# A change to a kernel

A Trainium2 kernel in Tile. Each change is traced through the code before it is run; then its result is given, and at the end why.

## The inputs

From the reference program:

~~~python
kernel_name = 'mk_cond_resid_d2_seqx_r4_52c477'
_drawn_inputs = setup_inputs
def setup_inputs(seed: int=0):
    np.random.seed(seed)
    _w = jnp.asarray
    def _rec_inputs():
        import jax
        import jax.numpy as jnp
        _rk = jax.random.key(seed)
        x = -0.000125 + 0.9999 * jax.random.normal(jax.random.fold_in(_rk, 1), (8, 256, 1024), jnp.float32)
        _lenS = 256 - jax.random.randint(jax.random.fold_in(_rk, 7), (8,), 0, max(1, 256 // 4) + 1, jnp.int32)
        _lenS2 = 256 - jax.random.randint(jax.random.fold_in(_rk, 8), (8,), 0, max(1, 256 // 4) + 1, jnp.int32)
        itok_B_0_7 = jax.random.randint(jax.random.fold_in(_rk, 11), (8,), 0, 8, jnp.int32)
        itok_B_0_15 = jax.random.randint(jax.random.fold_in(_rk, 12), (8,), 0, 16, jnp.int32)
        return (x, itok_B_0_7, itok_B_0_15)
    x, itok_B_0_7, itok_B_0_15 = _rec_inputs()
    def _L0_cond_setup():
        import jax, jax.numpy as jnp
        import numpy as np
        TOP_K = 2
        LANG_BIAS = 5.0
        SCALING = 32.0 / 16.0
        LANGUAGE_PAD_ID = -1
        key = jax.random.key(seed)
        ks = jax.random.split(key, 6)
        B, T, D, O, E, R = (4, 512, 1024, 1024, 8, 16)
        x = jax.random.normal(ks[0], (B, T, D), dtype=jnp.float32)
        language_ids = jax.random.randint(ks[1], (B,), 0, E).astype(jnp.int64)
        W = jax.random.normal(ks[2], (O, D), dtype=jnp.float32) * (1.0 / np.sqrt(D))
        Wr = jax.random.normal(ks[3], (E, D), dtype=jnp.float32) * (1.0 / np.sqrt(D))
        A = jax.random.normal(ks[4], (E, R, D), dtype=jnp.float32) * (1.0 / np.sqrt(D))
        Bm = jax.random.normal(ks[5], (O, R), dtype=jnp.float32) * 0.0
        Bm = jnp.broadcast_to(Bm, (E, O, R)) + jax.random.normal(ks[5], (E, O, R), dtype=jnp.float32) * 0.02
        return {'x': x, 'language_ids': language_ids, 'W': W, 'Wr': Wr, 'A': A, 'B': Bm}
    _L0_cond_all = _L0_cond_setup()
    _L0_cond_in = {k: v for k, v in _L0_cond_all.items() if k in ('W', 'Wr', 'A', 'B')}
    del _L0_cond_all
    def _L1_cond_setup():
        import jax, jax.numpy as jnp
        import numpy as np
        MAX_LORAS = 16
        IN, OUT = (1024, 1024)
        B, S = (8, 512)
        key = jax.random.key(seed)
        k1, k2, k3 = jax.random.split(key, 3)
        x = jax.random.normal(k1, (B, S, IN), dtype=jnp.float32)
        adapter_ids = jax.random.randint(k2, (B,), 0, MAX_LORAS)
        weight = jax.random.normal(k3, (MAX_LORAS, OUT, IN), dtype=jnp.float32) * 0.02
        return {'x': x, 'adapter_ids': adapter_ids, 'weight': weight}
    _L1_cond_all = _L1_cond_setup()
    _L1_cond_in = {k: v for k, v in _L1_cond_all.items() if k in ('weight',)}
    del _L1_cond_all
    return {'x': x, 'itok_B_0_7': itok_B_0_7, 'itok_B_0_15': itok_B_0_15, 'L0_cond_W': _L0_cond_in['W'], 'L0_cond_Wr': _L0_cond_in['Wr'], 'L0_cond_A': _L0_cond_in['A'], 'L0_cond_B': _L0_cond_in['B'], 'L1_cond_weight': _L1_cond_in['weight']}
def setup_inputs(seed=0):
    import zlib
    import numpy as np
    out = dict(_drawn_inputs(seed))
    spreads = {}
    factors = {'L0_cond_Wr': 4.977}
    for name, (base, spread) in spreads.items():
        noise = np.random.default_rng([zlib.crc32(name.encode()), seed]).standard_normal(out[name].shape)
        drawn = base * np.exp(spread * noise) if base else spread * noise
        out[name] = jnp.asarray(drawn.astype(out[name].dtype))
    for name, factor in factors.items():
        out[name] = (out[name] * factor).astype(out[name].dtype)
    return out
~~~

## The kernel

This version passes the check below.

~~~python
from contextlib import ExitStack
import concourse.bass as bass
import concourse.tile as tile
from concourse import mybir
from concourse.bass import ts
from concourse.masks import make_identity
from concourse._compat import with_exitstack
F32 = mybir.dt.float32
I32 = mybir.dt.int32
AF = mybir.ActivationFunctionType
ALU = mybir.AluOpType
AX = mybir.AxisListType
PSUM = bass.MemoryType.PSUM
P = 128
NE = 8
LANG_BIAS = 5.0
SCALING = 2.0
NEG = -3.0e38
WARM = 6
@with_exitstack
def kernel_body(
    ctx: ExitStack,
    tc: tile.TileContext,
    xT: bass.AP,
    lang: bass.AP,
    adapt: bass.AP,
    w11T: bass.AP,
    wT: bass.AP,
    awT: bass.AP,
    bT: bass.AP,
    w1: bass.AP,
    out: bass.AP,
):
    nc = tc.nc
    D = O = 1024
    E = NE
    ER = awT.shape[2] - E
    EA = ER + E
    R = ER // E
    NB = lang.shape[1]
    NAD = w1.shape[0]
    S = 256
    KC = D // P
    KH = KC // 2
    TH = NB * S // 2
    TQ = TH // 2
    OG = O // 2
    OQ = OG // 2
    C = TH // P
    CQ = C // 2
    SH = S // 2
    const = ctx.enter_context(tc.tile_pool(name="const", bufs=1))
    blocks = ctx.enter_context(tc.tile_pool(name="blocks", bufs=1))
    sub1 = ctx.enter_context(tc.tile_pool(name="sub1", bufs=1))
    sub2 = ctx.enter_context(tc.tile_pool(name="sub2", bufs=2))
    sub3 = ctx.enter_context(tc.tile_pool(name="sub3", bufs=1))
    psum = ctx.enter_context(tc.tile_pool(name="psum", bufs=1, space=PSUM))
    IJ = ("11", "12", "21", "22")
    xb = {ij: blocks.tile([P, KH, TH], F32, name=f"x{ij}") for ij in IJ}
    yb = {ij: blocks.tile([P, KH, TH], F32, name=f"y{ij}") for ij in IJ}
    wb = {ij: blocks.tile([P, KH, OG], F32, name=f"w{ij}") for ij in IJ}
    def flat(blk):
        return blk.rearrange("p k n -> p (k n)")
    def pair(name, n):
        return psum.tile([P, 2, TQ], F32, name=name, tag=f"pair{n}")
    def single(name, n):
        return psum.tile([P, TQ], F32, name=name, tag=f"single{n}")
    def halves(pair_):
        return [pair_[:, v, :] for v in range(2)]
    def singles(name):
        return [single(f"{name}{v}", v) for v in range(2)]
    role = [0, 1, 2]
    def roles(name):
        a, x, b = role
        role[:] = [x, b, a]
        return lambda which: pair(f"{which}_{name}", dict(A=a, X=x, B=b)[which])
    def yq(ij):
        return flat(yb[ij]).rearrange("p (q m n) -> p q m n", q=4, m=2)
    def xk(k, j, c):
        return xb[f"{k // KH + 1}{j+1}"][:, k % KH, c * TQ : (c + 1) * TQ]
    aw_sb = flat(yb["12"])[:, : KC * EA].rearrange("p (k e) -> p k e", k=KC)
    hT = [flat(yb["22"])[:, j * C * ER : (j + 1) * C * ER].rearrange("p (c e) -> p c e", c=C) for j in range(2)]
    QS = P // 4
    squares = [flat(yb["22"])[:, (2 + j) * C * ER : (3 + j) * C * ER] for j in range(2)]
    small = {}
    def rtile(shape, tag):
        if tag not in small:
            n = 1
            for s in shape[1:]:
                n *= s
            at = small.get(None, KC * EA)
            small[None] = at + n
            t = flat(yb["12"])[:, at : at + n]
            small[tag] = t if len(shape) == 2 else t.rearrange("p (c e) -> p c e", c=shape[1])
        return small[tag]
    b_sb = const.tile([ER, O], F32, name="b_sb")
    ids = const.tile([1, 2, NB], I32, name="ids")
    def load_x(queue, i, j, c, k0, k1):
        queue.dma_start(
            xb[f"{i+1}{j+1}"][:, k0:k1, c * TQ : (c + 1) * TQ], xT[i, j, c, k0:k1].rearrange("k p n -> p k n")
        )
    def load_w(i, j):
        nc.sync.dma_start(wb[f"{i+1}{j+1}"], wT[2 * i + j - 1])
    def load_w11(queue, h, k0, k1):
        queue.dma_start(
            wb["11"][:, k0:k1, h * OQ : (h + 1) * OQ], w11T[h, k0:k1].rearrange("k p n -> p k n")
        )
    def load_aw(queue, k0, k1):
        queue.dma_start(aw_sb[:, k0:k1, :], awT[k0:k1].rearrange("k p e -> p k e"))
    load_w11(nc.scalar, 0, 2, 3)
    load_x(nc.sync, 0, 0, 0, 2, 3)
    load_aw(nc.scalar, 2, 4)
    load_x(nc.sync, 0, 0, 0, 3, 4)
    load_w11(nc.scalar, 0, 3, 4)
    load_x(nc.sync, 0, 0, 0, 0, 1)
    load_w11(nc.scalar, 0, 0, 2)
    load_x(nc.sync, 0, 0, 0, 1, 2)
    load_aw(nc.scalar, 0, 2)
    load_w11(nc.sync, 1, 0, 4)
    load_x(nc.sync, 0, 0, 1, 0, 2)
    load_x(nc.sync, 0, 0, 1, 2, 4)
    load_aw(nc.sync, 4, 8)
    load_x(nc.sync, 1, 0, 0, 0, 4)
    load_x(nc.sync, 1, 0, 1, 0, 4)
    load_x(nc.sync, 0, 1, 0, 0, 4)
    load_x(nc.sync, 1, 1, 0, 0, 4)
    load_x(nc.sync, 0, 1, 1, 0, 4)
    load_x(nc.sync, 1, 1, 1, 0, 4)
    load_w(0, 1)
    nc.sync.dma_start(b_sb, bT)
    load_w(1, 1)
    load_w(1, 0)
    ident = const.tile([P, P], F32, name="ident")
    make_identity(nc, ident)
    desc_i = const.tile([P, E], I32, name="desc_i")
    nc.gpsimd.iota(desc_i, pattern=[[-1, E]], base=E, channel_multiplier=0)
    ecol_i = const.tile([P, E], I32, name="ecol_i")
    nc.gpsimd.iota(ecol_i, pattern=[[1, E]], base=0, channel_multiplier=0)
    desc = const.tile([P, E], F32, name="desc")
    nc.vector.tensor_copy(desc, desc_i)
    ecol = const.tile([P, E], F32, name="ecol")
    nc.vector.tensor_copy(ecol, ecol_i)
    nc.gpsimd.dma_start(ids[:, 0, :], lang)
    nc.gpsimd.dma_start(ids[:, 1, :], adapt)
    ids_f = const.tile([1, 2 * NB], F32, name="ids_f")
    bias = const.tile([P, NB, E], F32, name="bias")
    aid_i = const.tile([1, NB], I32, name="aid_i")
    ones = const.tile([1, P], F32, name="ones")
    nc.vector.memset(ones, 1.0)
    def use_ids(wide):
        nc.vector.tensor_tensor(
            bias,
            wide.unsqueeze(2).to_broadcast([P, NB, E]),
            ecol.unsqueeze(1).to_broadcast([P, NB, E]),
            ALU.is_equal,
        )
        nc.vector.tensor_scalar(bias, bias, LANG_BIAS, None, ALU.mult)
    def use_adapter_ids():
        nc.vector.tensor_copy(ids_f, ids.rearrange("o t b -> o (t b)"))
        wrap = const.tile([1, NB], F32, name="wrap")
        nc.vector.tensor_scalar(wrap, ids_f[:, NB:], 0.0, float(NAD), ALU.is_lt, ALU.mult)
        nc.vector.tensor_tensor(wrap, ids_f[:, NB:], wrap, ALU.add)
        nc.vector.tensor_scalar(aid_i, wrap, 0.0, float(NAD - 1), ALU.max, ALU.min)
    def copy(out_, x, scale=1.0):
        if scale == 1.0:
            nc.scalar.copy(out_, x)
        else:
            nc.scalar.activation(out_, x, AF.Copy, scale=scale)
    def tt(out_, x, y, op):
        nc.vector.tensor_tensor(out_, x, y, op)
    def add(out_, x, y):
        tt(out_, x, y, ALU.add)
    def minus(out_, x, y):
        tt(out_, x, y, ALU.subtract)
    def add_identity(blk, k0=0, k1=KH):
        d = bass.AP(blk.tensor, blk.offset + k0 * (OG + P), [blk.ap[0], [OG + P, k1 - k0], [1, P]])
        add(d, d, ident.unsqueeze(1).to_broadcast([P, k1 - k0, P]))
    hg = [const.tile([ER, 4, C, QS], F32, name=f"hg{j}") for j in range(2)]
    lg = [rtile([P, C, E], f"lg{j}") for j in range(2)]
    gate8 = {}
    projected = {}
    def project(j, c, banks=None, some=range(KC), first=True, last=True):
        if first:
            projected[j, c] = banks
        ps = projected[j, c]
        for k in some:
            for r in range(CQ):
                v, u = divmod(r, 2)
                nc.tensor.matmul(
                    ps[v][:, u * EA : (u + 1) * EA],
                    lhsT=xk(k, j, c)[:, ts(r, P)],
                    rhs=aw_sb[:, k, :],
                    start=(first and k == some[0] and u == 0),
                    stop=(last and k == some[-1]),
                    skip_group_check=True,
                )
    def take(j, c):
        ps = projected[j, c]
        b0 = (2 * j + c) * (CQ // 2)
        for v in range(2):
            two = slice(c * CQ + 2 * v, c * CQ + 2 * v + 2)
            h = ps[v][:, : 2 * EA].rearrange("p (u e) -> p u e", u=2)
            add(lg[j][:, two, :], h[:, :, ER:], bias[:, b0 + v, :].unsqueeze(1).to_broadcast([P, 2, E]))
            nc.scalar.copy(hT[j][:, two, :], h[:, :, :ER])
    def first_max(src, j, n):
        m = rtile([P, C], f"m{n}")
        place = rtile([P, C, E], f"place{n}")
        first = rtile([P, C], f"first{n}")
        hot = rtile([P, C, E], f"hot{n}")
        wide = [P, C, E]
        return m, hot, [
            lambda: nc.vector.tensor_reduce(m, src, AX.X, ALU.max),
            lambda: tt(place, src, m.unsqueeze(2).to_broadcast(wide), ALU.is_equal),
            lambda: tt(place, place, desc.unsqueeze(1).to_broadcast(wide), ALU.mult),
            lambda: nc.vector.tensor_reduce(first, place, AX.X, ALU.max),
            lambda: tt(hot, place, first.unsqueeze(2).to_broadcast(wide), ALU.is_equal),
        ]
    def gating(j):
        m1, hot1, ops1 = first_max(lg[j], j, 1)
        rest = rtile([P, C, E], "rest")
        m2, hot2, ops2 = first_max(rest, j, 2)
        dm = rtile([P, C], "dm")
        ex = rtile([P, C], "ex")
        den = rtile([P, C], "den")
        g1 = rtile([P, C], "g1")
        g2 = rtile([P, C], "g2")
        wide = [P, C, E]
        def onto_h():
            h = hT[j].rearrange("p c (e r) -> p (c e) r", r=R)
            g = hot1.rearrange("p c e -> p (c e)").unsqueeze(2).to_broadcast([P, C * E, R])
            tt(h, h, g, ALU.mult)
        ops = ops1 + [
            lambda: nc.vector.scalar_tensor_tensor(rest, hot1, NEG, lg[j], ALU.mult, ALU.add)
        ] + ops2 + [
            lambda: minus(dm, m2, m1),
            lambda: nc.scalar.activation(ex, dm, AF.Exp),
            lambda: nc.vector.tensor_scalar(den, ex, 1.0, None, ALU.add),
            lambda: nc.vector.reciprocal(g1, den),
            lambda: nc.vector.tensor_scalar(g1, g1, -SCALING if j else SCALING, None, ALU.mult),
            lambda: tt(g2, g1, ex, ALU.mult),
            lambda: tt(hot1, hot1, g1.unsqueeze(2).to_broadcast(wide), ALU.mult),
            lambda: tt(hot2, hot2, g2.unsqueeze(2).to_broadcast(wide), ALU.mult),
            lambda: add(hot1, hot1, hot2),
        ]
        return [(0.26, f) for f in ops] + [(us(2 * TQ), onto_h), (us(2 * TQ), lambda: turn(j))]
    def turn(j):
        nc.vector.transpose(squares[j], hT[j].rearrange("p n (b r) -> p b n r", b=4))
        v = squares[j].rearrange("p (b n) -> p b n", b=4)
        for a in range(4):
            for b in range(4):
                to = hg[j][b * QS : (b + 1) * QS, a].rearrange("p n q -> p (n q)")
                if a != b:
                    nc.sync.dma_start(to, v[a * QS : (a + 1) * QS, b])
                else:
                    nc.gpsimd.tensor_copy(to, v[a * QS : (a + 1) * QS, b])
    def turned(j, c):
        return hg[j][:, :, c * CQ : (c + 1) * CQ, :].rearrange("p a n q -> p n a q")
    bdiff = const.tile([ER, OG + 3 * OQ], F32, name="bdiff")
    def b_differences():
        minus(bdiff[:, :OG], b_sb[:, :OG], b_sb[:, OG:])
        for n, x in enumerate((b_sb[:, :OG], b_sb[:, OG:], bdiff[:, :OG])):
            minus(bdiff[:, OG + n * OQ : OG + (n + 1) * OQ], x[:, :OQ], x[:, OQ:])
    def b_part(rows):
        x = (b_sb[:, :OG], b_sb[:, OG:], bdiff[:, :OG])[rows]
        return x[:, :OQ], x[:, OQ:], bdiff[:, OG + rows * OQ : OG + (rows + 1) * OQ]
    now = {"pe": 0.0, "dve": 0.0}
    events = {}
    queue = []
    done = {}
    hold = [""]
    def us(n):
        return (n + 66) / 960
    def vec(t, fn, key=None):
        fn()
        now["dve"] += t
        done[key] = events[key] = now["dve"] + 0.1
    def event(name, later=0.0):
        events[name] = now["pe"] + later
    def free(q):
        return max((events[w] for w in q[1]), default=0.0) if all(w in events for w in q[1]) else None
    def ahead(until):
        while now["dve"] < until:
            may = [
                (t, i)
                for i, t in enumerate(map(free, queue))
                if t is not None and t < until and queue[i][2][0] in (hold[0] or queue[i][2][0])
            ]
            ready = [i for t, i in may if t <= now["dve"]]
            if ready:
                t, _, key, fn = queue.pop(ready[0])
                vec(t, fn, key)
            elif may:
                now["dve"] = min(may)[0]
            else:
                return
    def force(key):
        if key not in done:
            n = [q[2] for q in queue].index(key)
            for q in [q for q in queue[: n + 1] if free(q) is not None]:
                queue.remove(q)
                now["dve"] = max(now["dve"], free(q))
                vec(q[0], q[3], q[2])
        assert key in done, key
        now["pe"] = max(now["pe"], done[key] + 0.1)
    def after(t, fn, key=None):
        ahead(now["pe"])
        now["dve"] = max(now["dve"], now["pe"] + 0.2)
        vec(t, fn, key)
    def block_sums(fn, out_, x, y, n, what=(), name=None):
        w = KH // n
        cut = lambda t, c: t[:, c * w : (c + 1) * w, :]
        size = out_.shape[2] * w
        return [
            (us(size), what, f"{name}{c}", lambda c=c: fn(cut(out_, c), cut(x, c), cut(y, c))) for c in range(n)
        ]
    def w_sum(fn, out_, x, y, what=(), name=None):
        return block_sums(fn, wb[out_], wb[x], wb[y], 2, what, name)
    def negate_w(out_, x):
        for c in (0, 2):
            copy(wb[out_][:, c : c + 2], wb[x][:, c : c + 2], -1.0)
    def add_w(out_, x):
        for c in (0, 2):
            nc.gpsimd.dma_start(wb[out_][:, c : c + 2], wb[x][:, c : c + 2], accum_op=ALU.add)
    subs = {}
    NQ = TQ // 2
    spare = lambda at, n: flat(xb["11"])[:, at : at + n]
    def third(key, leaf, lhs, rhs, place, what):
        ra = lambda i, j: lhs()[:, j, ts(i, P)]
        rb = lambda i, j: rhs()[:, i, ts(j, NQ)]
        n0, n1 = slice(0, NQ), slice(NQ, TQ)
        t, own = {}, {}
        at = {"r13": 0, "r2": P, "r4": 2 * P, "q13": 3 * P, "q2": 3 * P + NQ, "q4": 3 * P + 2 * NQ}
        me = f"{key}:L{leaf}"
        def op(name, tag, fn, x, y, what):
            width = P if name[0] == "r" else NQ
            def run():
                if place == 0:
                    t[name] = sub3.tile([P, width], F32, name=f"{name}_{key}{leaf}", tag=tag)
                elif place == 3:
                    t[name] = flat(yb["12"])[:, 2048 + at[tag] : 2048 + at[tag] + width]
                else:
                    t[name] = spare(1536 + (place - 1) * 1152 + at[tag], width)
                fn(t[name], *(t[v] if isinstance(v, str) else v() for v in (x, y)))
            return us(width), what, f"{me}.{name}", run
        A, B = (lambda i, j: lambda: ra(i, j)), (lambda i, j: lambda: rb(i, j))
        ops = [
            op("r1", "r13", add, A(1, 0), A(1, 1), what),
            op("q1", "q13", minus, B(0, 1), B(0, 0), what),
            op("r2", "r2", minus, "r1", A(0, 0), what),
            op("q2", "q2", minus, B(1, 1), "q1", what),
            op("r4", "r4", minus, A(0, 1), "r2", what),
            op("q4", "q4", minus, B(1, 0), "q2", what),
        ]
        ops3 = [
            op("r3", "r13", minus, A(0, 0), A(1, 0), (f"{me}.5", f"{me}.r2")),
            op("q3", "q13", minus, B(1, 1), B(0, 1), (f"{me}.5", f"{me}.q2")),
        ]
        def piece(n, acc=None, banks=None, fresh=False):
            if n in (1, 5):
                own[n] = (single(f"P{n}_{key}{leaf}", n // 5) if banks is None else banks[n // 5])[:, n0]
            for x in {3: ("r4",), 4: ("q4",), 5: ("r1", "q1"), 6: ("r2", "q2", "P1"), 7: ("r3", "q3", "P6")}.get(n, ()):
                force(f"{me}.{x}")
            out_, l, r = {
                1: lambda: (own[1], ra(0, 0), rb(0, 0)),
                2: lambda: (acc[:, 0, n0], ra(0, 1), rb(1, 0)),
                3: lambda: (acc[:, 0, n1], t["r4"], rb(1, 1)),
                4: lambda: (acc[:, 1, n0], ra(1, 1), t["q4"]),
                5: lambda: (own[5], t["r1"], t["q1"]),
                6: lambda: (own[1], t["r2"], t["q2"]),
                7: lambda: (own[1], t["r3"], t["q3"]),
            }[n]()
            nc.tensor.matmul(out_, lhsT=l, rhs=r, start=(n in (1, 5) or fresh and n in (2, 4)), stop=True, skip_group_check=True)
            now["pe"] += 0.432
            event(f"{me}.{n}", 0.2)
        def take(n, dest, base=None, sub=False):
            cut = lambda v: {1: v[:, 0, n0], 6: v[:, 0, n1], 5: v[:, :, n1]}[n]
            if n == 7:
                cut = lambda v: v[:, 1, :].rearrange("p (j n) -> p j n", j=2)
            src = own[5 if n == 5 else 1]
            if n in (5, 7):
                src = src.unsqueeze(1).to_broadcast([P, 2, NQ])
            evict(NQ if n in (1, 6) else TQ, cut(dest), src, None if base is None else cut(base), f"{me}.P{n}", sub)
        return ops, ops3, piece, take
    def make_subs(key, w, x, leaves=(), what=(), last=(), place=0, early=False):
        before = (f"{last}:P7",) if last else ()
        leaf2 = what + ((f"{last}:L2.7",) if last else ())
        def a(i, j):
            return wb[w][:, 2 * j : 2 * j + 2, i * OQ : (i + 1) * OQ]
        def b(i, j):
            return xb[x][:, 2 * i : 2 * i + 2, j * TQ : (j + 1) * TQ]
        t = {}
        def op(name, fn, x, y, what):
            pool = sub2 if name[1] == "2" else sub1
            width = OQ if name[0] == "s" else TQ
            def run():
                if place and name[1] == "1":
                    at = 0 if name[0] == "s" else 512
                    t[name] = spare(at, 2 * width).rearrange("p (k n) -> p k n", k=2)
                else:
                    t[name] = pool.tile([P, 2, width], F32, name=f"{name}_{key}", tag=name)
                fn(t[name], *(t[v] if isinstance(v, str) else v for v in (x, y)))
            return us(2 * width), what, f"{key}.{name}", run
        late = [
            (us(2 * OQ), (f"{key}:P6",), f"{key}.s4", lambda: minus(t["s2"], a(0, 1), t["s2"])),
            (us(2 * TQ), (f"{key}:P6",), f"{key}.t4", lambda: minus(t["t2"], b(1, 0), t["t2"])),
        ]
        deep = {}
        if 2 in leaves:
            deep[2] = third(key, 2, lambda: a(0, 1), lambda: b(1, 0), 0, leaf2)
        if 3 in leaves:
            deep[3] = third(key, 3, lambda: t["s2"], lambda: b(1, 1), 1, (f"{key}:P6",))
        if 4 in leaves:
            deep[4] = third(key, 4, lambda: a(1, 1), lambda: t["t2"], 3 if early else 2, (f"{key}:P6",))
        subs[key] = (a, b, t, late, deep)
        return [
            op("s1", add, a(1, 0), a(1, 1), what),
            op("t1", minus, b(0, 1), b(0, 0), what),
            op("s2", minus, "s1", a(0, 0), what),
            op("t2", minus, b(1, 1), "t1", what),
        ] + (deep[2][0] if 2 in leaves else []) + [
            op("s3", minus, a(0, 0), a(1, 0), what + before),
            op("t3", minus, b(1, 1), b(0, 1), what + before),
        ]
    def evict(n, dest, acc, base=None, key=None, sub=False):
        if base is None:
            copy(dest, acc, -1.0 if sub else 1.0)
            done[key] = now["pe"] + us(n) + 0.2
        else:
            after(us(n), lambda: minus(dest, base, acc) if sub else add(dest, acc, base), key)
    def multiply(up=None, tokens=None):
        def mm(acc, lhs, rhs, first=False, rows=None, c=0, part=(0, 1), ms=(0, 1)):
            steps = [(lhs[:, k, ts(m, P)], rhs[:, k, :], m) for k in part for m in ms] if part else []
            if up is not None and rows is not None:
                steps += [(up[rows][:, ts(m, P)], turned(tokens, c), m) for m in ms]
            for i, (l, r, m) in enumerate(steps):
                nc.tensor.matmul(
                    acc[:, m, :],
                    lhsT=l,
                    rhs=r,
                    start=(first and i < len(ms)),
                    stop=(i >= len(steps) - len(ms)),
                    skip_group_check=True,
                )
                now["pe"] += 0.859
        return mm
    def opening(key, dest):
        idle = pair("idle", 2)
        for i in range(WARM):
            nc.tensor.matmul(idle[:, 0, :P], lhsT=ident, rhs=ident, start=True, stop=True)
        mm = multiply()
        ops = make_subs(key, "11", "11")
        sums_of = [ops[i][3] for i in range(6)]
        a, b, t, late, _ = subs.pop(key)
        X = pair(f"X_{key}", 0)
        A = pair(f"A_{key}", 1)
        add_identity(wb["11"], 0, 2)
        mm(X, a(0, 1), b(1, 0), True, part=(0,))
        project(0, 0, singles("ps_h_0_0"), (2,), last=False)
        mm(X, a(0, 1), b(1, 0), part=(1,))
        nc.scalar.copy(dest[:, 0], X)
        project(0, 0, None, (3,), False, False)
        mm(A, a(0, 0), b(0, 0), True, part=(0,))
        project(0, 0, None, (0,), False, False)
        mm(A, a(0, 0), b(0, 0), part=(1,))
        project(0, 0, None, (1,), False, False)
        use_adapter_ids()
        add_identity(wb["11"], 2, 4)
        for f in sums_of[:4]:
            f()
        q1, q2, q3 = (dest[:, q] for q in (1, 2, 3))
        ops, ops3, piece, out = third(key, 5, lambda: t["s1"], lambda: t["t1"], 0, ())
        for o in ops[:2]:
            vec(o[0], o[3], o[2])
        add(dest[:, 0], A, dest[:, 0])
        wide = pair("ids_wide", 2)[:, 0, :NB]
        nc.tensor.matmul(wide, lhsT=ones, rhs=ids_f[:, :NB], start=True, stop=True)
        use_ids(wide)
        own = halves(pair(f"P5_{key}", 0))
        B = pair(f"B_{key}", 2)
        def both(n):
            out(n, q3)
            out(n, q1)
        def add_B(q):
            for m, n in ((0, 2 * NQ), (1, NQ)):
                add(q[:, m, :n], B[:, m, :n], q[:, m, :n])
        piece(1, banks=own)
        piece(5, banks=own)
        both(1)
        mm(A, t["s2"], t["t2"])
        event(f"{key}:P6")
        for o in ops[2:]:
            vec(o[0], o[3], o[2])
        for f in sums_of[4:]:
            f()
        for o in ops3:
            vec(o[0], o[3], o[2])
        late[0][3]()
        next_leaf = third(key, 3, lambda: t["s2"], lambda: b(1, 1), 3, ())
        for o in next_leaf[0]:
            vec(o[0], o[3], o[2])
        late[1][3]()
        piece(6)
        both(6)
        for n in (2, 3, 4):
            piece(n, B, fresh=True)
        project(0, 0, None, (KH,), False, False)
        piece(7)
        both(7)
        add(q1, A, q1)
        for q in (q3, q1):
            out(5, q, q)
        add_B(q3)
        project(0, 0, None, range(KH + 1, KC), False)
        take(0, 0)
        ops, ops3, piece, out = next_leaf
        mm(A, t["s3"], t["t3"])
        add(dest[:, 3], A, dest[:, 3])
        quarter = halves(pair("ps_h_0_1", 0))
        chunk = lambda k: project(0, 1, quarter, (k,), k == 0, k == KC - 1)
        chunk(0)
        piece(1)
        out(1, q1, q1)
        piece(5)
        for o in ops3:
            vec(o[0], o[3], o[2])
        chunk(1)
        piece(6)
        out(6, q1, q1)
        next_leaf = third(key, 4, lambda: a(1, 1), lambda: t["t2"], 0, ())
        for o in next_leaf[0]:
            vec(o[0], o[3], o[2])
        chunk(2)
        for n in (2, 3, 4):
            piece(n, B)
        chunk(3)
        piece(7)
        out(7, q1, q1)
        last_out = out
        ops, ops3, piece, out = next_leaf
        last_out(5, q1, q1)
        add_B(q1)
        chunk(4)
        chunk(5)
        piece(1)
        out(1, q2)
        piece(5)
        for o in ops3:
            vec(o[0], o[3], o[2])
        chunk(6)
        piece(6)
        out(6, q2)
        for n in (2, 3, 4):
            piece(n, A)
        chunk(7)
        piece(7)
        out(7, q2)
        add_identity(wb["22"])
        negate_w("21", "21")
        b_differences()
        out(5, q2, q2)
        add(q2, A, q2)
    def product(key, base, dest, lora=None, tokens=None, sub=False, joined=None):
        a, b, t, late, deep = subs.pop(key)
        mm = multiply(dict(zip("01d", b_part(lora))) if lora is not None else None, tokens)
        new = roles(key)
        old = [base[:, q] if base is not None else None for q in range(4)]
        at = [dest[:, q] for q in range(4)]
        def need(*names):
            for n in names:
                force(f"{key}.{n}")
        def put(q, acc, more=False, name=None):
            evict(2 * TQ, at[q], acc, at[q] if more else old[q], f"{key}.{name}", sub)
        def join(q):
            if joined is not None:
                y, x = joined
                nc.gpsimd.dma_start(y[:, q], x[:, q], accum_op=ALU.add)
                events[f"{key}:join{q}"] = now["dve"] + 8.0
        own = list(deep[2][1]) if 2 in deep else []
        own += late[:1] + (deep[3][0] if 3 in deep else []) + late[1:] + (deep[4][0] if 4 in deep else [])
        own += (deep[3][1] if 3 in deep else []) + (deep[4][1] if 4 in deep else [])
        rest = list(queue)
        queue[:] = [q for q in rest if q[2].startswith(key)] + own + [q for q in rest if not q[2].startswith(key)]
        A = new("A")
        mm(A, a(0, 0), b(0, 0), True)
        X = new("X")
        nc.scalar.copy(X, A)
        if 2 in deep:
            _, _, piece, take = deep[2]
            B = new("B")
            if key == "2":
                need("s1", "t1")
                mm(B, t["s1"], t["t1"], True, ms=(0,))
            piece(1)
            take(1, at[0], old[0], sub)
            up_late = key in ("2", "5")
            if key != "2":
                need("s1", "t1")
                mm(B, t["s1"], t["t1"], True, None if up_late else "1", 1, ms=(0,))
            piece(5)
            need("s2", "t2")
            mm(A, t["s2"], t["t2"])
            event(f"{key}:P6", 0.2)
            put(1, A, name="A6")
            piece(6)
            take(6, at[0], old[0], sub)
            mm(B, t["s1"], t["t1"], True, "1", 1, ms=(1,))
            if up_late:
                mm(B, None, None, False, "1", 1, part=(), ms=(0,))
            put(3, B, name="B5")
            for n in (2, 3, 4):
                piece(n, X)
            mm(X, None, None, False, "0", 0, part=())
            piece(7)
            take(7, at[0], old[0], sub)
            take(5, at[0], at[0], sub)
            put(0, X, True, "X2")
        else:
            B = new("B")
            need("s1", "t1")
            mm(B, t["s1"], t["t1"], True, "1", 1)
            put(3, B, name="B5")
            need("s2", "t2")
            mm(A, t["s2"], t["t2"])
            event(f"{key}:P6", 0.2)
            put(1, A, name="A6")
            mm(X, a(0, 1), b(1, 0), False, "0", 0)
            put(0, X, name="X2")
        join(0)
        need("s3", "t3", "A6")
        mm(A, t["s3"], t["t3"])
        event(f"{key}:P7", 0.2)
        put(3, A, True, "A7")
        join(3)
        if 4 in deep:
            _, _, piece4, take4 = deep[4]
            piece4(1)
            take4(1, at[2], old[2], sub)
        if 3 in deep:
            hold[0] = key
            _, _, piece, take = deep[3]
            force(f"{key}.X2")
            piece(1, banks=halves(X))
            take(1, at[1], at[1], sub)
            force(f"{key}.B5")
            mm(B, None, None, False, "d", 1, part=())
            piece(5, banks=halves(X))
            if 4 in deep:
                piece4(5)
            piece(6)
            take(6, at[1], at[1], sub)
            if 4 in deep:
                piece4(6)
                take4(6, at[2], old[2], sub)
            for n in (2, 3, 4):
                piece(n, B)
            piece(7)
            take(7, at[1], at[1], sub)
            take(5, at[1], at[1], sub)
            if 4 in deep:
                force(f"{key}.A7")
                mm(A, None, None, False, "1", 0, part=())
        elif 4 in deep:
            need("s4", "B5")
            mm(B, t["s2"], b(1, 1), False, "d", 1, ms=(0,))
            piece4(5)
            mm(B, t["s2"], b(1, 1), False, "d", 1, ms=(1,))
            piece4(6)
            take4(6, at[2], old[2], sub)
        else:
            need("s4", "B5")
            mm(B, t["s2"], b(1, 1), False, "d", 1)
        put(1, B, True, "B3")
        join(1)
        if 4 in deep:
            if 3 not in deep:
                force(f"{key}.A7")
                mm(A, None, None, False, "1", 0, part=())
            for n in (2, 3, 4):
                piece4(n, A)
            piece4(7)
            take4(7, at[2], old[2], sub)
            take4(5, at[2], at[2], sub)
            put(2, A, True, "A4")
        else:
            need("t4", "A7")
            mm(A, a(1, 1), t["t2"], False, "1", 0)
            put(2, A, name="A4")
        join(2)
        hold[0] = ""
        ahead(now["pe"])
    todo = []
    def pump(place, last=7):
        share = sum(t[0] for t in todo) / (last - place + 1)
        i = 0
        while i < len(todo) and (share > 0.3 or place == last):
            if todo[i][1] > place:
                i += 1
                continue
            t, _, fn = todo.pop(i)
            fn()
            share -= t
    def pieces(fn, out_, x, y, n):
        return [(t, 0, f) for t, _, _, f in block_sums(fn, out_, x, y, n)]
    half_of = lambda ij, i: flat(xb[ij])[:, i * KH * OG : (i + 1) * KH * OG].rearrange(
        "p (k n) -> p k n", k=KH
    )
    rawset = [
        {"12": half_of("12", 0), "22": half_of("12", 1), "11": wb["12"], "21": wb["11"], "t": wb["21"]},
        {"12": half_of("21", 0), "11": half_of("21", 1), "22": half_of("22", 0), "21": half_of("22", 1), "t": wb["22"]},
    ]
    s_last = []
    syset = [
        [lambda i=i: spare(i * 512, 512) for i in range(3)] + [lambda: s_last[0]],
        [lambda i=i: spare(1536 + i * 512, 512) for i in range(4)],
    ]
    sums, adapter = {}, {}
    order = [b for b in range(NB // 2, NB)] + [b for b in range(NB // 2)]
    def load_w1(u, *which):
        if u >= NB:
            return
        if u not in adapter:
            b = order[u]
            adapter[u] = nc.sync.value_load(aid_i[0:1, b : b + 1], min_val=0, max_val=NAD - 1)
        for ij in which:
            i, g = int(ij[0]) - 1, int(ij[1]) - 1
            nc.sync.dma_start(
                rawset[u % 2][ij], w1[bass.ds(adapter[u], 1), g, i].rearrange("a p k n -> p (a k) n")
            )
    def prep_w1(u, first):
        v = rawset[u % 2]
        return (
            [(0.69, first, lambda: add_identity(v["11"])), (0.69, first, lambda: add_identity(v["22"]))]
            + [(t[0], first, t[2]) for t in pieces(minus, v["12"], v["12"], v["11"], 2)]
            + [(t[0], first, t[2]) for t in pieces(minus, v["t"], v["22"], v["12"], 2)]
        )
    def yhalf(b):
        j, r = divmod(b, NB // 2)
        c, s = divmod(r, 2)
        def half(i, k):
            v = yq(f"{k+1}{j+1}").rearrange("p (r c) m n -> p r c m n", c=2)[:, :, c]
            return v[:, :, :, s * S + i * SH : s * S + (i + 1) * SH]
        return half
    def prep_y(u):
        half = yhalf(order[u])
        if not s_last:
            s_last.append(sub1.tile([P, 512], F32, name="s_last", tag="s3"))
        sums[u] = [t().rearrange("p (r m n) -> p r m n", r=2, m=2) for t in syset[u % 2]]
        s1, s2, s3, s4 = sums[u]
        return [
            (0.69, 0, lambda: add(s1, half(1, 0), half(1, 1))),
            (0.69, 0, lambda: minus(s2, s1, half(0, 0))),
            (0.69, 0, lambda: minus(s3, half(0, 0), half(1, 0))),
            (0.69, 0, lambda: minus(s4, half(0, 1), s2)),
        ]
    def adapt(u):
        b = order[u]
        half = yhalf(b)
        s1, s2, s3, s4 = sums[u]
        w = rawset[u % 2]
        accs = {}
        new = roles(f"1_{u}")
        def mm(name, lhs, rhs, first=False):
            if first:
                accs[name] = new(name)[:, 0, :]
            for k in range(KH):
                nc.tensor.matmul(
                    accs[name],
                    lhsT=lhs[:, k // 2, k % 2, :],
                    rhs=rhs[:, k, :],
                    start=(first and k == 0),
                    stop=(k == KH - 1),
                    skip_group_check=True,
                )
            return accs[name]
        def store(i, o0=0, o1=O, queue=nc.sync):
            r = b * S + i * SH
            queue.dma_start(out[r : r + SH, o0:o1], z[i][:, o0:o1])
        z = [
            pool.tile([P, O], F32, name=f"z_{u}_{i}", tag=tag)
            for i, (pool, tag) in enumerate(((sub1, "t1"), (sub1, "t3")) if u % 2 else ((sub2, "t2"), (sub2, "t2")))
        ]
        c11, c12, c21, c22 = (z[i][:, ts(j, OG)] for i in range(2) for j in range(2))
        if u + 1 == NB:
            adapt_last(half, sums[u], w, z, mm, store)
            return
        neg = b >= NB // 2
        join = minus if neg else add
        def onto(dest, acc):
            join(dest, dest, acc)
        def first(dest, acc):
            copy(dest, acc, -1.0 if neg else 1.0)
        first(c11, mm("A", half(0, 0), w["11"], True))
        for t in pieces(minus, w["11"], w["t"], w["11"], 2):
            t[2]()
        pump(1)
        first(c22, mm("B", s1, w["12"], True))
        load_w1(u + 2, "12")
        pump(2)
        first(c12, mm("A", s2, w["t"]))
        for t in pieces(minus, w["t"], w["21"], w["t"], 2):
            t[2]()
        pump(3)
        onto(c11, mm("X", half(0, 1), w["21"], True))
        load_w1(u + 2, "21")
        pump(4)
        onto(c22, mm("A", s3, w["11"]))
        load_w1(u + 2, "11")
        pump(5)
        onto(c12, mm("B", s4, w["22"]))
        store(0)
        load_w1(u + 2, "22")
        pump(6)
        first(c21, mm("A", half(1, 1), w["t"]))
        store(1)
        pump(7)
    def adapt_last(half, sy, w, z, mm, store):
        s1, s2, s3, s4 = sy
        m = OG // 2
        accs = [t[:, :m] for t in singles("A_last")]
        c11, c12, c21, c22 = (z[i][:, ts(j, OG)] for i in range(2) for j in range(2))
        def in_two(lhs, rhs, first=False):
            for v, acc in enumerate(accs):
                for k in range(KH):
                    nc.tensor.matmul(
                        acc,
                        lhsT=lhs[:, k // 2, k % 2, :],
                        rhs=rhs[:, k, ts(v, m)],
                        start=(first and k == 0),
                        stop=(k == KH - 1),
                        skip_group_check=True,
                    )
                yield ts(v, m), acc
        for o, acc in in_two(half(0, 0), w["11"], True):
            copy(c11[:, o], acc)
        for t in pieces(minus, w["11"], w["t"], w["11"], 2):
            t[2]()
        copy(c22, mm("B", s1, w["12"], True))
        for o, acc in in_two(s2, w["t"]):
            copy(c12[:, o], acc)
        for t in pieces(minus, w["t"], w["21"], w["t"], 2):
            t[2]()
        add(c11, mm("X", half(0, 1), w["21"], True), c11)
        for o, acc in in_two(s3, w["11"]):
            add(c22[:, o], acc, c22[:, o])
        store(1, OG, O)
        add(c12, mm("B", s4, w["22"]), c12)
        store(0)
        ends = in_two(half(1, 1), w["t"])
        o, acc = next(ends)
        nc.vector.tensor_copy(c21[:, o], acc)
        store(1, 0, m)
        o, acc = next(ends)
        nc.scalar.copy(c21[:, o], acc)
        store(1, m, OG, nc.scalar)
    ctx.enter_context(tc.manual_schedule())
    y11, y12, y21, y22 = (yq(ij) for ij in IJ)
    def run(ops):
        for o in ops:
            vec(o[0], o[3], o[2])
    def add_x(out_, x, k0=0, k1=KH):
        nc.gpsimd.dma_start(xb[out_][:, k0:k1], xb[x][:, k0:k1], accum_op=ALU.add)
    def add_raw(out_, i, j):
        for c in range(2):
            nc.gpsimd.dma_start(
                xb[out_][:, :, c * TQ : (c + 1) * TQ], xT[i, j, c].rearrange("k p n -> p k n"), accum_op=ALU.add
            )
    def raw(out_, i, j):
        for c in range(2):
            nc.sync.dma_start(xb[out_][:, :, c * TQ : (c + 1) * TQ], xT[i, j, c].rearrange("k p n -> p k n"))
    opening("1", y21)
    add_w("21", "22")
    add_w("11", "21")
    done.clear()
    now["pe"], now["dve"] = 0.0, 6.0
    event("S2", 16.0)
    after(0.4, lambda: take(0, 1))
    for i, (t, f) in enumerate(gating(0)):
        vec(t, f, "gates0")
    project(1, 0, halves(pair("ps_h_1_0", 2)))
    now["pe"] += 7.5
    subs2 = make_subs("2", "12", "21", (2, 4), early=True)
    run(subs2[:2])
    after(0.4, lambda: take(1, 0))
    run(subs2[2:])
    project(1, 1, singles("ps_h_1_1"))
    now["pe"] += 7.5
    force("gates0")
    after(0.4, lambda: take(1, 1))
    landed = const.tile([ER, 4], F32, name="landed")
    nc.gpsimd.tensor_copy(landed, hg[0][:, :, 0, 0])
    for k in (0, 2):
        add_x("12", "11", k, k + 2)
    event("T1", 17.0)
    for k in (0, 2):
        add_x("22", "12", k, k + 2)
    event("T2", 30.0)
    queue += [(t, (), f"gate{i}", f) for i, (t, f) in enumerate(gating(1))]
    queue += make_subs("5", "21", "12", (2, 3, 4), ("T1",), "2", 1)
    product("2", y21, y11, 0, 0)
    negate_w("12", "12")
    add_w("12", "11")
    event("S4", 10.0)
    raw("21", 0, 1)
    add_raw("21", 1, 1)
    event("T3", 30.0)
    queue += make_subs("6", "11", "22", (2, 4), ("T2", "S2"), "5", 0)
    product("5", None, y22, 1, 1)
    negate_w("21", "22")
    add_w("21", "11")
    event("S3", 10.0)
    raw("12", 1, 1)
    event("x22", 14.0)
    queue += make_subs("3", "12", "12", (2, 4), ("x22", "S4"), "6", 1)
    product("6", y21, y21, sub=True)
    add_raw("22", 1, 0)
    event("T4", 20.0)
    queue += make_subs("7", "21", "21", (2,), ("T3", "S3"), "3", 0)
    product("3", y22, y12, 2, 1, joined=(y12, y21))
    load_w1(0, "21", "12", "22", "11")
    event("w0", 18.0)
    queue += make_subs("4", "22", "22", (2, 3, 4), ("T4",), "7", 1)
    product("7", y21, y21, joined=(y22, y21))
    queue += [(t, ("w0",), f"4.w{i}", f) for i, (t, _, f) in enumerate(prep_w1(0, 0))]
    y0 = []
    def prep_y0(i):
        y0[:] = y0 or prep_y(0)
        y0[i][2]()
    queue += [(0.6, ("4:L3.7", "7:join2"), f"4.y{i}", lambda i=i: prep_y0(i)) for i in range(4)]
    product("4", y21, y21, 1, 0)
    for q in list(queue):
        q[3]()
    load_w1(1, "22", "12", "11", "21")
    role[1:] = role[2], role[1]
    for u in range(NB):
        if u + 1 < NB:
            todo += prep_y(u + 1)
            todo += prep_w1(u + 1, 4)
        adapt(u)
def kernel(
    x,
    itok_B_0_7,
    itok_B_0_15,
    L0_cond_W,
    L0_cond_Wr,
    L0_cond_A,
    L0_cond_B,
    L1_cond_weight,
):
    import numpy as np
    import concourse.bacc as bacc
    from concourse.bass_utils import run_bass_kernel_spmd
    x, W, Wr, A, Bm, W1 = (
        np.asarray(v) for v in (x, L0_cond_W, L0_cond_Wr, L0_cond_A, L0_cond_B, L1_cond_weight)
    )
    NB, S, D = x.shape
    O = W.shape[0]
    E, R, _ = A.shape
    def k_major(m):
        return m.T.reshape(D // P, P, m.shape[0])
    arrays = {
        "xT": x.reshape(2, 2, 512, 2, 4, P).transpose(3, 0, 1, 4, 5, 2),
        "lang": np.asarray(itok_B_0_7).reshape(1, NB),
        "adapt": np.asarray(itok_B_0_15).reshape(1, NB),
        "w11T": W[:512, :512].reshape(2, 256, 4, P).transpose(0, 2, 3, 1),
        "wT": W.reshape(2, 512, 2, 4, P).transpose(0, 2, 4, 3, 1).reshape(4, P, 4, 512)[1:],
        "awT": np.concatenate([k_major(A.reshape(E * R, D)), k_major(Wr)], 2),
        "bT": Bm.transpose(0, 2, 1).reshape(E * R, O),
        "w1": W1.reshape(-1, 2, O // 2, 2, 4, P).transpose(0, 1, 3, 5, 4, 2),
    }
    arrays = {f"{n}_dram": np.ascontiguousarray(a) for n, a in arrays.items()}
    nc = bacc.Bacc("TRN2", target_bir_lowering=False, num_devices=1)
    args = [
        nc.dram_tensor(n, a.shape, mybir.dt.from_np(a.dtype), kind="ExternalInput").ap()
        for n, a in arrays.items()
    ]
    args.append(nc.dram_tensor("out_dram", (NB * S, O), F32, kind="ExternalOutput").ap())
    with tile.TileContext(nc) as tc:
        kernel_body(tc, *args)
    r = run_bass_kernel_spmd(nc, [arrays], core_ids=[0])
    return r.results[0]["out_dram"].reshape(NB, S, O)
~~~

## The check

Each version is built for the chip and then run in the instruction-level simulator with its race detector on. The run must end, and the outputs must be finite and agree with the reference within bounds. A version can fail by a data race, a semaphore race, a deadlock, NaN or inf, wrong values, a read of memory that it has not written, or a refusal by the build. The simulator fills memory that was never written with NaN and refuses most reads of bytes that still belong to an earlier tile. Tile gives a tile its slot at its first write; tiles of one tag take their slots in the order in which the code first writes them, while other ready work may be reordered; a deadlock over slots is found when the kernel is built.

## Change 1, to the kernel above

~~~diff
--- before.py
+++ after.py
@@ -878,7 +878,7 @@
         vec(t, f, "gates0")
     project(1, 0, halves(pair("ps_h_1_0", 2)))
     now["pe"] += 7.5
-    subs2 = make_subs("2", "12", "21", (2, 4), early=True)
+    subs2 = make_subs("2", "12", "21", (2, 3, 4), early=True)
     run(subs2[:2])
     after(0.4, lambda: take(1, 0))
     run(subs2[2:])
@@ -895,6 +895,7 @@
         add_x("22", "12", k, k + 2)
     event("T2", 30.0)
     queue += [(t, (), f"gate{i}", f) for i, (t, f) in enumerate(gating(1))]
+    gates = queue[-1][2]
     queue += make_subs("5", "21", "12", (2, 3, 4), ("T1",), "2", 1)
     product("2", y21, y11, 0, 0)
     negate_w("12", "12")
@@ -904,6 +905,7 @@
     add_raw("21", 1, 1)
     event("T3", 30.0)
     queue += make_subs("6", "11", "22", (2, 4), ("T2", "S2"), "5", 0)
+    force(gates)
     product("5", None, y22, 1, 1)
     negate_w("21", "22")
     add_w("21", "11")
@@ -920,7 +922,7 @@
     event("w0", 18.0)
     queue += make_subs("4", "22", "22", (2, 3, 4), ("T4",), "7", 1)
     product("7", y21, y21, joined=(y22, y21))
-    queue += [(t, ("w0",), f"4.w{i}", f) for i, (t, _, f) in enumerate(prep_w1(0, 0))]
+    queue += [(t, ("w0", "4:L3.7"), f"4.w{i}", f) for i, (t, _, f) in enumerate(prep_w1(0, 0))]
     y0 = []
     def prep_y0(i):
         y0[:] = y0 or prep_y(0)
~~~

### Trace

1. The hunks.
   - `make_subs("2", ..., (2, 3, 4), early=True)` adds leaf 3 to product "2". Its temporaries have place 1, the range `spare(1536 + ...)` of `xb["11"]`.
   - `gates = queue[-1][2]` records the last gate key.
   - `force(gates)` before product "5" emits gate work (`yb["12"]` small tiles, `hT[1]`, `hg[1]`).
   - The `4.w` entries now also wait for event `4:L3.7`.

2. Space. `xb` holds 4*1024 = 4096 floats per partition. Place 1 spans 1536 to 1536+3*128+3*256 = 2688. Product "5" puts s1 at 0..512 and t1 at 512..1536, and leaf 4 of "5" starts at 2688. Of product "5"'s temporaries nothing overlaps except leaf 3 of "5", which waits on `5:P6` and so is emitted after product "2". Pools and tags gain no tile.

3. Is `xb["11"]` still needed when leaf 3 writes it? Its last reader is `add_x("12", "11", k, k + 2)`, emitted before product "2"; later loads of x blocks come from `xT`. The temporaries are slices of one tracked tile, so the writes wait for those DMAs. Program order gives no cycle: the DMAs depend only on earlier projections and on `landed`.

4. Are the leaf-3 operands emitted before use? `piece(1)` reads `t["s2"]` after s4 without forcing s4, and `piece4(1)` reads `t["t2"]` after t4, now queued behind six more ops. The modelled clock decides.
   - At entry pe=15.0, dve=21.50.
   - A ends at 18.44, the B half at 20.15, piece 1 at 20.59, piece 5 at 21.02, A6's matmuls at 24.45. `2:P6` is 24.65.
   - A6's `after` first runs L2.r3, L2.q3 and some gates; dve reaches 25.84, then 26.18 after `take(6)`.
   - B's remaining four steps bring pe to 28.32. `ahead(28.32)` in `put(3, B)` runs s4 (26.78), then r1, q1, r2, q2, r4, q4 of leaf 3 (28.39).
   - B5 ends at 29.66. Pieces 2, 3, 4, the X update and piece 7 take pe to 31.77. `ahead` in `take(7)` then runs t4 (30.79) and leaf 4's r1, q1, r2, q2.
   So s4 and t4 both precede `piece4(1)` and `piece(1)`, which come after A7 (pe above 35).

5. The rest of leaf 3. `piece(5)`, `piece(6)`, pieces 3 and 4 and `piece(7)` force r1/q1, r2/q2, r4, q4, r3/q3. The r3 and q3 ops wait for `2:L3.5` and `2:L3.r2`; both names are written, by `event` and `vec`. r3 reuses r1's bytes after piece 5 read them, a tracked reuse.

6. PSUM. `piece(1, banks=halves(X))` starts in X's two 2 KiB banks after `force("2.X2")`, whose key `put(0, X, True, "X2")` sets. The Trainium skill states that a starting matmul clears a whole bank's bits; halves 0 and 1 are separate banks and X is already evicted. B keeps its bits after B5, so pieces 2, 3 and 4 (start False) and the "d" up-projection accumulate onto s1·t1, as the Winograd sum requires. Destination `at[1]` was written by A6 first.

7. Can the gates be starved? Under `hold[0] = "2"` only keys beginning with '2' run, so gates may remain at the end. Product "5" would then read `turned(1, ...)` and overwrite `yb["22"]`, where `hT[1]` lies at 1024..2048. `force(gates)` emits every free entry up to the last gate; the gates have an empty wait tuple, so each is free and the assertion holds. The last entry is `turn(1)`, so `hg[1]` is written before product "5" in program order.

8. Do delayed gates meet other data? Their small tiles end at 1088+520 = 1608 of `yb["12"]`, below leaf 4's 2048. Operations emitted between touch `wb["12"]`, `xb["21"]` and `xb` accumulations, none of which the gates use. The turn DMAs sit on the sync queue behind `raw("21", ...)`, which waits only for readers in product "2". No later instruction is needed by an earlier one.

9. The last hunk. `4:L3.7` is the event name that product "4" (leaves 2, 3, 4) sets. A force before it skips the w entries because `free` returns None; later `ahead` or the final loop over `queue` emits them, w before y. They only add onto loaded w1 blocks and `wb["21"]`, whose product "7" reads are past. `adapt(0)` follows the flush.

10. The riskiest new access is leaf 3's unforced read of `t["s2"]` after s4. The `ahead(now["pe"])` inside B5's eviction emits s4 well before it, and X2 comes later still. The gates starved by the hold are covered by `force(gates)`. No fault remains, so the forecast is that the version passes.

Verdict before the run: it passes the check (chance of passing: 89 in 100).

### Result

The version passed the check.

## Why change 1 passed

A near version read memory that it had not written, or went out of bounds:

~~~text
RuntimeError: Attempt to read data for sbuf tensor hg1_131 (id: 30) accessed memory that's uninitialized
~~~

From that version to this one:

~~~diff
--- before.py
+++ after.py
@@ -896,4 +896,5 @@
     event("T2", 30.0)
     queue += [(t, (), f"gate{i}", f) for i, (t, f) in enumerate(gating(1))]
+    gates = queue[-1][2]
     queue += make_subs("5", "21", "12", (2, 3, 4), ("T1",), "2", 1)
     product("2", y21, y11, 0, 0)
@@ -905,4 +906,5 @@
     event("T3", 30.0)
     queue += make_subs("6", "11", "22", (2, 4), ("T2", "S2"), "5", 0)
+    force(gates)
     product("5", None, y22, 1, 1)
     negate_w("21", "22")
@@ -921,5 +923,5 @@
     queue += make_subs("4", "22", "22", (2, 3, 4), ("T4",), "7", 1)
     product("7", y21, y21, joined=(y22, y21))
-    queue += [(t, ("w0",), f"4.w{i}", f) for i, (t, _, f) in enumerate(prep_w1(0, 0))]
+    queue += [(t, ("w0", "4:L3.7"), f"4.w{i}", f) for i, (t, _, f) in enumerate(prep_w1(0, 0))]
     y0 = []
     def prep_y0(i):
~~~

With leaf 3, product "2" sets `hold[0] = key`, and `ahead` then takes only keys beginning with "2". By the trace's clock about half of the 22 gate entries are still queued there, `turn(1)` last. The closing `ahead(now["pe"])` finds `now["dve"]` already later, because each eviction sets it at least 0.2 past the tensor clock. Product "5" then moves its own entries ahead of the gates, yet its `mm(B, t["s1"], t["t1"], True, "1", 1, ms=(1,))` reads `turned(1, 1)`, a view of `hg[1]` that only `turn(1)` fills.

The near version lacks `force(gates)`, and its run stopped on `hg1_131` being uninitialized. That matmul is likely the read; the message names only the tensor. `gates = queue[-1][2]` names the last gate key, and `force(gates)` emits every free entry up to it. Gates wait on nothing, so all are free, and `turn(1)` is emitted before product "5".

The rule comes from the code: emission order must put the writer before the reader. The message confirms it. In the starting kernel product "2" has leaves 2 and 4, so product "2" never sets the hold.

On a chip. No chip run of this version is shown, and a pass in the simulator leaves that open.

The trace in hindsight. The forecast was right, and step 7 decided it: it found the gates starved by the hold and closed them with `force(gates)`. The clock of step 4 and the 1608 of step 8 recount correctly.

Step 5 is false in "The r3 and q3 ops wait for `2:L3.5` and `2:L3.r2`": q3 waits for `2:L3.5` and `2:L3.q2`. Step 9 is false in "They only add onto loaded w1 blocks and `wb["21"]`": two entries add the identity, and the other four are subtractions, two of them writing `wb["21"]`. Step 6 is loose in "starts in X's two 2 KiB banks": by `banks[n // 5]`, piece 1 starts only in the first bank and piece 5 in the second. None of these changes the outcome.

The pass settles, for the simulator, the unforced read of `t["s2"]` that step 10 ranked as riskiest.

To carry over. When a change makes a product set `hold`, find which queued entries it starves, and check that the producer of every buffer the next product reads is emitted before that read, with a `force` where nothing else emits it in time.
